# A change to a kernel

A Trainium2 kernel in raw Bass. Each change is traced through the code before it is run; then its result is given, and at the end why.

## The inputs

From the reference program:

~~~python
kernel_name = 'mk_cond_seq_d2_seqx_r8_16bda9'
~~~

The reference program's inputs, by name, type and shape:

~~~text
x: float32 [4, 256, 256]
cond_2048: float32 [4, 256]
pos_BxS: int32 [4, 256]
mask_1x1xSxS_ff0: float32 [1, 1, 256, 256]
mask_Bx1xSxS_bf1: bool [4, 1, 256, 256]
L0_cond_Wqkv: float32 [768, 256]
L0_cond_q_bias: float32 [256]
L0_cond_v_bias: float32 [256]
L0_cond_scale_mul_log: float32 [1, 16, 1, 1]
L0_cond_Wproj: float32 [256, 256]
L0_cond_bproj: float32 [256]
L0_cond_Wada: float32 [1536, 256]
L0_cond_bada: float32 [1536]
L0_cond_Wfc1: float32 [1024, 256]
L0_cond_bfc1: float32 [1024]
L0_cond_Wfc2: float32 [256, 1024]
L0_cond_bfc2: float32 [256]
L1_cond_norm_w: float32 [256, 256]
L1_cond_qkv_w: float32 [768, 256]
L1_cond_scale: float32 [4]
L1_cond_out_w: float32 [256, 256]
~~~

## The kernel

This version passes the check below. Parts that the changes do not touch are left out, as marked.

~~~python
from contextlib import ExitStack
import numpy as np
import concourse.bass as bass
from concourse import mybir
F32 = mybir.dt.float32
F32R = mybir.dt.float32r
BF16 = mybir.dt.bfloat16
I32 = mybir.dt.int32
ALU = mybir.AluOpType
ACT = mybir.ActivationFunctionType
AX = mybir.AxisListType
P = 128
B, L, C = 4, 256, 256
NT = B * L // P
TB = L // P
FC = C // P
H0, D0 = 16, C // 16
PAIRS = H0 // 2
SLOT = 64
H1, D1 = 4, C // 4
HID = 4 * C
HC = HID // P
LN_EPS = 1e-6
LOG100 = float(np.log(np.float32(100.0)))
NEG = -1e30
RING = 3
R_PF, R_SML, R_SC = 0, 512, 528
R_END = 532
FILL = 2
ORDER = [(name, *map(int, filter(None, rest.split(".")))) for name, _, rest in (word.partition(":") for word in """
busy:0 busy:1 const_sel const_v busy:2 busy:3 silu qkv_bias busy:4 busy:5 busy:6 busy:7 busy:8 stats0:0 norm0:0
split_wqkv0:0 ada split_wqkv0:1 split0:0 normed0:0 busy:9 busy:10 busy:11 busy:12 head_scales key_scales
stats0:1 stats0:2 norm0:1 busy:13 busy:14 busy:15 const_stack busy:16 qk0:0.0 qk0:0.1 normed0:1 sums0:0 split0:1
ada_rest square0:0.0 square0:0.1 busy:17 root0:0 stats0:3 square0:1.0 square0:1.1 hi0:0.0 hi0:0.1 bias_count
v0:0 v0:1 norm0:2 busy:18 unit0:0.0 unit0:0.1 flag qk0:1.0 lo0:0.0 qk0:1.1 lo0:0.1 normed0:2 gamma_rows
turnq0:0.0 turnq0:0.1 turnk0:0.0 turnk0:0.1 gamma:0 gamma:1 sums0:1 split0:2 norm0:3 max0:0.0 max0:0.1 max0:0.2
max0:0.3 hi0:1.0 max0:0.4 hi0:1.1 unit0:1.0 unit0:1.1 max0:0.5 root0:1 lo0:1.0 lo0:1.1 qk0:2.0 normed0:3 qk0:2.1
max0:0.6 sums0:2 turnk0:1.0 turnk0:1.1 max0:0.7 neg0:0 turnq0:1.0 turnq0:1.1 shift0:0 split0:3 square0:2.0
square0:2.1 split_wproj gamma:2 gamma:3 max0:1.0 busy:19 score0:0.0 max0:1.1 score0:0.1 max0:1.2 score0:0.2
root0:2 score0:0.3 max0:1.3 value0:0.0 max0:1.4 unit0:2.0 unit0:2.1 score0:0.4 score0:0.5 hi0:2.0 qk0:3.0
qk0:3.1 max0:1.5 score0:0.6 take0:0.0 value0:0.1 max0:1.6 lo0:2.0 score0:0.7 hi0:2.1 v0:2 max0:1.7 value0:0.2
turnq0:2.0 value0:0.3 neg0:1 take0:0.1 lo0:2.1 shift0:1 out0:0.0 turnq0:2.1 turnk0:2.0 turnk0:2.1 xbias0:0 mask
sums0:3 out0:0.1 score0:1.0 score0:1.1 max0:2.0 max0:2.1 score0:1.2 score0:1.3 max0:2.2 value0:1.0 max0:2.3
unit0:3.0 heads0:0 value0:1.1 square0:3.0 square0:3.1 take0:1.0 max0:2.4 score0:1.4 score0:1.5 max0:2.5 max0:2.6
root0:3 score0:1.6 xbias1:0 max0:2.7 unit0:3.1 score0:1.7 xbias0:1 hi0:3.0 hi0:3.1 neg0:2 value0:1.2 value0:1.3
lo0:3.0 lo0:3.1 shift0:2 turnq0:3.0 turnq0:3.1 heads0_lo:0 proj0:0 stats1:0 turnk0:3.0 turnk0:3.1 take0:1.1
out0:1.0 score0:2.0 score0:2.1 max0:3.0 max0:3.1 score0:2.2 score0:2.3 split_w1 max0:3.2 value0:2.0 max0:3.3
# ... lines 48 to 68 left out
FIRST_SCORE = min(i for i, step in enumerate(ORDER) if step[0] == "max0")
# ... lines 70 to 86 left out
        return [(("qk", tiles[i]), "act")]
# ... lines 88 to 90 left out
        return [((name[4] + "T", tiles[i], u), "act") for u in range(2)]
# ... lines 92 to 116 left out
class Ring:
    def __init__(self, order):
        self.number, self.emptied = {}, {}
        counts = {"dve": 0, "act": 0}
        for step in order:
            for key, engine in units_of(step):
                assert key not in self.number, key
                self.number[key] = len(self.number)
                counts[engine] += 1
                self.emptied[key] = (engine, counts[engine])
        self.keys = list(self.number)
def positions(order, kinds):
    out = {}
    for step in order:
        if step[0] in kinds:
            out[(kinds.index(step[0]), step[1])] = len(out)
    return out
def build(nc, x, wqkv, wproj, wada, wfc1, wfc2, wnorm, wqkv1, wout1, cols, rows, rope, bias, mask, out):
    ring_plan = Ring(ORDER)
    stat_no = positions(ORDER, ["stats0", "stats1", "stats2"])
    norm_keys = [key[1:] for key in ring_plan.keys if key[0] == "xT"]
    norm_no = {key: n for n, key in enumerate(norm_keys)}
    with ExitStack() as ctx:
        def sb(name, shape, dt=F32):
            return ctx.enter_context(nc.sbuf_tensor(name, shape, dt))
        def sem(name):
            return ctx.enter_context(nc.semaphore(name))
        xs = sb("xs", [P, NT, C])
# ... lines 145 to 151 left out
        stack = sb("stack", [P, TB, 2 * H0, SLOT], F32R)
# ... lines 153 to 155 left out
        vs = sb("vs", [P, 3, TB, H0, 32])
# ... lines 157 to 160 left out
        qk = sb("qk", [P, TB, 2 * C])
        qn = sb("qn", [P, TB, 2 * C])
        o_raw = sb("o_raw", [P, 2, 2 * L])
        o_tok = sb("o_tok", [P, TB, C])
        at_hi, at_lo = (sb(n, [P, FC, L], F32R) for n in ("at_hi", "at_lo"))
        row = sb("row", [P, R_END])
        col = sb("col", [P, 24])
        rope_sb = sb("rope_sb", [P, TB, 2, D1 // 2])
        bias_sb = sb("bias_sb", [P, TB, L])
        mask_add = sb("mask_add", [P, B, TB, L], BF16)
        ident = sb("ident", [P, P])
        ident_b = sb("ident_b", [P, P], BF16)
        ones = sb("ones", [P, 32])
        sel = sb("sel", [P, H1, P], F32R)
# ... lines 175 to 177 left out
        sm = sb("sm", [P, H0])
        sqs = sb("sqs", [P, 2 * H1])
        half_neg = sb("half_neg", [P, TB])
        half_pos = sb("half_pos", [P, H1])
        bnst = sb("bnst", [P, 3, B, TB, 6])
        mv = sb("mv", [P, 3, B, TB, 2])
        ve = sb("ve", [P, 3, B, TB])
        rstd = sb("rstd", [P, 3, B, TB])
        zero_col = sb("zero_col", [P, 1])
        ss = sb("ss", [P, TB, 2 * H0])
        rn = sb("rn", [P, TB, 2 * H0])
        nt = sb("nt", [P, TB, 2 * H0])
# ... lines 190 to 193 left out
        sums1 = sb("sums1", [P, 2, H1])
        inv1 = sb("inv1", [P, 2, H1])
        cnt = sb("cnt", [P, 1])
        qvb = sb("qvb", [P, 2 * C], F32R)
        two_ones = sb("two_ones", [P, P], F32R)
        sign = sb("sign", [P, 2])
        flag = sb("flag", [1, 1], I32)
# ... lines 201 to 206 left out
        sel_f = o_raw[:, 1, :].rearrange("p (h n) -> p h n", h=H1)
# ... lines 208 to 213 left out
        rope_b = stage_a[:, 1024:2048].rearrange("p (t n) -> p t n", t=2)
# ... lines 215 to 227 left out
        psx = ctx.enter_context(nc.psum_tensor("psx", [P, 2, 2, TB, L], F32))
        ring = ctx.enter_context(nc.psum_tensor("ring", [P, RING, 512], F32))
        pv = ctx.enter_context(nc.psum_tensor("pv", [P, 512], F32))
# ... lines 231 to 236 left out
        qvb_zero, qvb_hi, qvb_ready = sem("q_v_bias_zero"), sem("q_v_bias_hi"), sem("q_v_bias_ready")
        mask_ready = sem("mask_ready")
        const_ready = sem("const_ready")
        ring_full = sem("ring_full")
        ring_dve, ring_act = sem("ring_emptied_by_vector"), sem("ring_emptied_by_scalar")
        silu_exp, silu_ready, silu2_ready = sem("silu_exp"), sem("silu_ready"), sem("silu_twice_ready")
        rows_hi, rows_ready = sem("gamma_rows_added"), sem("gamma_rows_ready")
        sml_min = sem("scale_mul_log_clamped")
        mod_ready = sem("mod_ready")
        scales_ready = sem("scales_ready")
        flag_ready = sem("flag_ready")
        w_hi, w_lo_d, w_lo_p = sem("weights_hi"), sem("weights_lo_vector"), sem("weights_lo_pool")
        xb_ready = sem("x_bias_ready")
        x2_ready, x2b_ready, x3_ready = sem("x2_ready"), sem("x2_bias_ready"), sem("x3_ready")
        stats_ready, rstd_ready = sem("stats_ready"), sem("rstd_ready")
        xh_ready, xmt_ready, xm_ready = sem("xh_ready"), sem("xmt_ready"), sem("xm_ready")
        sq_ready, seed_ready, rn_ready = sem("sq_ready"), sem("seed_ready"), sem("rn_ready")
        qn_ready, stk_hi, stk_lo = sem("qn_ready"), sem("stack_hi"), sem("stack_lo")
        stk_hi_first = sem("stack_hi_first")
# ... lines 256 to 264 left out
        dve_step, pool_step = sem("vector_step"), sem("pool_step")
        block = ctx.enter_context(nc.Block())
        def full(key):
            return ring_full, ring_plan.number[key] + 1
        def emptied(key):
            engine, value = ring_plan.emptied[key]
            return (ring_dve if engine == "dve" else ring_act), value
        def bank(key):
            return ring[:, ring_plan.number[key] % RING, :]
        def previous_in_bank(key):
            n = ring_plan.number[key] - RING
            return ring_plan.keys[n] if n >= 0 else None
        def stepper(eng, s):
            count = [0]
            def step(ins):
                count[0] += 1
                ins.then_inc(s, 1)
                eng.wait_ge(s, count[0])
            return step
        def last_matmul_of_norm(kind, b):
            return [("v", b), ("f1", b, HC // 2 - 1), ("v1", b)][kind]
# ... lines 286 to 288 left out
            def load_x(b):
                sp.dma_start(xs[:, TB * b:TB * b + TB, :].rearrange("p t n -> p (t n)"), x[b]).then_inc(s_x[b], 16)
# ... lines 291 to 308 left out
            def shift_rows(b):
                sp.wait_ge(*emptied(("shT", b)))
                for par in range(2):
                    sp.dma_start(qstk[SLOT * par + 48:SLOT * par + 50, b % 2, :, :].bitcast(F32),
                                 shs[2 * PAIRS * par:2 * PAIRS * (par + 1), :]).then_inc(shift_in, 16)
# ... lines 314 to 333 left out
        def _(pool):
# ... lines 335 to 347 left out
            def rstd_of(kind, b):
                pool.wait_ge(stats_ready, stat_no[(kind, b)] + 1)
                g.tensor_tensor(rstd[:, kind, b, :], ve[:, kind, b, :], half_neg[:, 0:TB], ALU.pow)\
                 .then_inc(rstd_ready, 1)
            def inverse_root(seeded, b, n):
                pool.wait_ge(seeded, b + 1)
                y, x_, t = rn[:, :, 0:n], ss[:, :, 0:n], nt[:, :, 0:n]
                for _ in range(3):
                    step(g.tensor_tensor(t, x_, y, ALU.mult))
                    step(g.tensor_tensor(t, t, y, ALU.mult))
                    step(g.tensor_scalar(t, t, -0.5, 1.5, ALU.mult, ALU.add))
                    step(g.tensor_tensor(y, y, t, ALU.mult))
            for step_ in ORDER:
                name, b = step_[0], step_[1] if len(step_) > 1 else None
                i_ = step_[2] if len(step_) > 2 else None
                if name == "const_stack":
                    step(g.memset(stack[:, :, :, 48:64].bitcast(F32), 0.0))
                    g.memset(stack[:, :, H0:2 * H0, 48:50].bitcast(F32), 1.0).then_inc(const_ready, 1)
                if name == "const_v":
                    step(g.memset(vs[:, :, :, :, 16:32], 0.0))
                    g.memset(vs[:, :, :, :, 16:17], 1.0).then_inc(const_ready, 1)
                if name == "const_sel":
                    step(g.memset(sel_f, 0.0))
                    for j in range(2):
                        step(g.affine_select(out=sel_f, in_=sel_f, compare_op=ALU.not_equal,
                                             fill=1.0, base=-H1 * j, pattern=[[-1, H1], [0, P]],
                                             channel_multiplier=1))
                    g.tensor_copy(sel[:, :, :], sel_f).then_inc(const_ready, 1)
                if name == "mask":
                    pool.wait_ge(s_mask, 16)
                    g.tensor_scalar(mask_add[:, :, :, :], mask_u8, -1.0, -NEG, ALU.add, ALU.mult)\
                     .then_inc(mask_ready, 1)
                if name in ("stats0", "stats1", "stats2"):
                    rstd_of(int(name[-1]), b)
                if name == "square0":
                    t = TB * b + i_
                    pool.wait_ge(*emptied(("qk", t)))
                    if t >= TB:
                        pool.wait_ge(stk_hi, t - TB + 1)
                        pool.wait_ge(stk_lo, t - TB + 1)
                    g.tensor_tensor(qn[:, t % TB, :], qk[:, t % TB, :], qk[:, t % TB, :], ALU.mult)\
                     .then_inc(sq_ready, 1)
                if name == "root0":
                    inverse_root(seed_ready, b, 2 * H0)
                    if b == 0:
                        pool.wait_ge(scales_ready, 1)
                    g.tensor_tensor(rn[:, :, 0:H0], rn[:, :, 0:H0], sm[:, :].unsqueeze(1).to_broadcast([P, TB, H0]),
                                    ALU.mult).then_inc(rn_ready, 1)
                if name == "xbias0":
                    tiles = slice(TB * b, TB * b + TB)
                    pool.wait_ge(*emptied(("gam", b)))
                    pool.wait_ge(xh_ready, norm_no[(0, b)] + 1)
                    if b >= 1:
                        pool.wait_ge(x2b_ready, b)
                    step(g.tensor_tensor(term, gam[:, b, 0:C], row[:, R_PF:R_PF + C], ALU.mult))
                    g.tensor_tensor(xs[:, tiles, :], xs[:, tiles, :], term.unsqueeze(1).to_broadcast([P, TB, C]),
                                    ALU.add).then_inc(xb_ready, 1)
                if name == "xbias1":
                    tiles = slice(TB * b, TB * b + TB)
# ... lines 407 to 456 left out
        def _(act):
            a = nc.scalar
            def split_hi(s, amount, dst, src):
                act.wait_ge(s, amount)
                a.activation(dst, src, ACT.Copy).then_inc(w_hi, 1)
# ... lines 462 to 481 left out
            def exps(n, free):
                act.wait_ge(s_full, n + 1)
                if free:
                    act.wait_ge(pv_full, free)
                a.activation(ps[:, n % 4], psx[:, n % 2], ACT.Exp).then_inc(exp_done, 1)
            def take_heads(key, read_before):
                act.wait_ge(*full(key))
                act.wait_ge(*full(read_before))
                src = bank(key).rearrange("p (f n) -> p f n", f=FC)
                a.activation(at[:, :, :], src, ACT.Copy)
                a.activation(at_hi[:, :, :], src, ACT.Copy).then_inc(ring_act, 1)
            def take_o(b, u):
                k = 2 * b + u
                act.wait_ge(pv_full, 4 * b + 2 * u + 2)
                if k >= 2:
                    act.wait_ge(*full(("oT", (k - 2) // 2, k % 2)))
                else:
                    act.wait_ge(const_ready, 4)
                    act.wait_ge(flag_ready, 1)
                    act.wait_ge(rows_ready, 1)
                a.activation(o_raw[:, k % 2, :], pv[:, :], ACT.Copy).then_inc(pv_taken, 1)
            for step_ in ORDER:
                name, b = step_[0], step_[1] if len(step_) > 1 else None
                i_ = step_[2] if len(step_) > 2 else None
                if name == "silu":
                    act.wait_ge(s_col, 16)
                    a.activation(silu[:, 0, :], col[:, 0:FC * B], ACT.Exp, scale=-1.0).then_inc(silu_exp, 1)
                if name == "qkv_bias":
                    act.wait_ge(s_qvb, 32)
                    a.activation(qvb_round.bitcast(F32R), qvb_twice, ACT.Copy).then_inc(qvb_hi, 1)
                if name == "head_scales":
                    act.wait_ge(sml_min, 1)
                    a.activation(sm[:, :], sm[:, :], ACT.Exp).then_inc(scales_ready, 1)
                if name == "split_wqkv0":
                    split_hi(s_wq, 16, wqkv_hi[:, b, :], stage_b[:, 3 * C * b:3 * C * (b + 1)])
                if name == "split_wproj":
                    split_hi(s_wp, 16, wp_hi[:, :, :], stage_b[:, FC * 3 * C:FC * 4 * C].rearrange("p (f n) -> p f n", f=FC))
                if name == "qk0":
                    t = TB * b + i_
                    act.wait_ge(*full(("qk", t)))
                    if t >= TB:
                        act.wait_ge(qn_ready, t - TB + 1)
                    a.activation(qk[:, t % TB, :], bank(("qk", t)), ACT.Copy).then_inc(ring_act, 1)
                if name == "v0":
                    act.wait_ge(*full(("v", b)))
                    if b >= 3:
                        act.wait_ge(pv_full, 4 * (b - 2))
                    if b == 0:
                        act.wait_ge(const_ready, 3)
                    for i in range(TB):
                        ins = a.activation(vs[:, b % 3, i, :, 0:D0],
                                           bank(("v", b))[:, i * C:(i + 1) * C].rearrange("p (a d) -> p a d", d=D0), ACT.Copy)
                    ins.then_inc(ring_act, 1)
                if name in ("normed0", "normed1", "normed2"):
                    modulate(int(name[-1]), b)
                if name == "gamma":
                    act.wait_ge(*full(("gam", b)))
                    if b == 0:
                        act.wait_ge(*full(("ada2",)))
                    a.activation(gam[:, b, :], bank(("gam", b)), ACT.Copy, scale=0.5).then_inc(ring_act, 1)
                if name == "hi0":
                    t = TB * b + i_
# ... lines 544 to 665 left out
        def _(pe):
            mm = nc.tensor.matmul
            def claim(key):
                before = previous_in_bank(key)
                if before is not None:
                    pe.wait_ge(*emptied(before))
                return bank(key)
            def three(dst, lhs, rhs, start, stop):
                mm(dst, lhs[0], rhs[0], start=start, stop=False)
                mm(dst, lhs[0], rhs[1], start=False, stop=False)
                return mm(dst, lhs[1], rhs[0], start=False, stop=stop)
            def transposes(dst, sources, idt=None):
                for i, src in enumerate(sources):
                    last = nc.tensor.transpose(dst[:, i * P:(i + 1) * P], src, ident[:, :])
                return last
            def adaptive(dst, chunks):
                for j in chunks:
                    for f in range(FC):
                        last = mm(dst[:, B * j:B * j + B], wada_sb[:, j // 2 % 2, f, j // 4, (j % 2) * P:(j % 2) * P + P],
                                  silu[:, 2, f * B:(f + 1) * B], start=(f == 0), stop=(f == FC - 1))
                return last
            def norm_transposed(kind, b):
                key = ("xT", kind, b)
                dst = claim(key)
                pe.wait_ge(xh_ready, norm_no[(kind, b)] + 1)
                transposes(dst, [xh[:, t, f * P:(f + 1) * P] for f in range(FC) for t in range(TB)])\
                    .then_inc(ring_full, 1)
            def operand(kind, b, f, tok):
                s = norm_no[(kind, b)] % 2
                return xm_hi[:, s, f, tok], xm_lo[:, s, f, tok]
# ... lines 696 to 708 left out
            def v_products(kind, b, key):
                dst = claim(key)
                pe.wait_ge(xm_ready, norm_no[(kind, b)] + 1)
                for i in range(TB):
                    tok = slice(i * P, i * P + P)
                    for f in range(FC):
                        if kind == 0 and f == 1:
                            mm(dst[:, i * C:(i + 1) * C], two_ones[:, :], qvb[:, C:2 * C], start=False, stop=False)
                        last = three(dst[:, i * C:(i + 1) * C], operand(kind, b, f, tok),
                                     (wqkv_hi[:, f, 2 * C:3 * C], wqkv_lo[:, f, 2 * C:3 * C]), f == 0, f == FC - 1)
                last.then_inc(ring_full, 1)
            def head_rows(par):
                return slice(SLOT * par, SLOT * par + SLOT)
# ... lines 722 to 738 left out
            def shift_transposed(b):
                dst = claim(("shT", b))
                pe.wait_ge(shp_ready, b + 1)
                for qc in range(TB):
                    last = nc.tensor.transpose(dst[0:4 * PAIRS, qc * P:(qc + 1) * P],
                                               shp[:, qc, :, :, :].rearrange("p a j h -> p (a j h)"), ident[:, :])
                last.then_inc(ring_full, 1)
# ... lines 746 to 762 left out
            def weighted_values(b, g):
                if g % 2 == 0 and (b or g):
                    pe.wait_ge(pv_taken, 2 * b + g // 2)
                pe.wait_ge(exp_done, PAIRS * b + 2 * g + 2)
                if g == 0:
                    pe.wait_ge(*emptied(("v", b)))
                    pe.wait_ge(const_ready, 3)
                cols_ = slice((g % 2) * L, (g % 2) * L + L)
                for kc in range(TB):
                    for i in range(4):
# ... lines 773 to 776 left out
            def output_token_major(b, u):
                key = ("oT", b, u)
                dst = claim(key)
                pe.wait_ge(pv_taken, 2 * b + u + 1)
                k = 2 * b + u
                transposes(dst, [o_raw[:, k % 2, i * P:(i + 1) * P] for i in range(4)]).then_inc(ring_full, 1)
            def heads_transposed(b, key, source):
                dst = claim(key)
                pe.wait_ge(*emptied(source))
                transposes(dst, [o_tok[:, t, f * P:(f + 1) * P] for f in range(FC) for t in range(TB)])\
                    .then_inc(ring_full, 1)
            def project(key, n, w):
                pe.wait_ge(at_ready, n + 1)
                dst = claim(key)
                for i in range(TB):
                    tok = slice(i * P, i * P + P)
                    for f in range(FC):
                        last = three(dst[:, i * C:(i + 1) * C], (at_hi[:, f, tok], at_lo[:, f, tok]),
                                     (w[0][:, f, :], w[1][:, f, :]), f == 0, f == FC - 1)
                last.then_inc(ring_full, 1)
            def keep_busy(count):
                for _ in range(count):
                    mm(psx[:, 0, 0], ident_b[:, :], ident_b[:, :].unsqueeze(1).to_broadcast([P, 4, P]),
                       start=True, stop=True)
            def walk(steps, with_bias):
                for step_ in steps:
# ... lines 803 to 833 left out
                    if name == "gamma":
                        dst = claim(("gam", b))
                        pe.wait_ge(rows_ready, 1)
                        if b == 0:
                            pe.wait_ge(const_ready, 4)
                        for part, stop in ((at_hi, False), (at_lo, True)):
                            last = mm(dst, sel[0:2 * B, b, :], part[0:2 * B, :, :].rearrange("p f n -> p (f n)"),
                                      start=not stop, stop=stop)
# ... lines 842 to 850 left out
                    if name in ("turnq0", "turnk0"):
# ... lines 852 to 854 left out
                        for u in range(2):
                            dst = claim((name[4] + "T", t, u))
                            if u == 0:
                                pe.wait_ge(stk_lo, t + 1)
                                pe.wait_ge(stk_hi, t + 1)
                            if (t, u) == (0, 0):
                                pe.wait_ge(const_ready, 2)
                            transposes(dst, [flat[:, base + (4 * u + i) * P:base + (4 * u + i + 1) * P]
                                             for i in range(4)]).then_inc(ring_full, 1)
                    if name == "max0":
# ... lines 865 to 966 left out
        def _(dve):
# ... lines 968 to 983 left out
            def split_lo(n, hi, lo, src):
                dve.wait_ge(w_hi, n)
                v.tensor_tensor(lo, src, hi, ALU.subtract).then_inc(w_lo_d, 1)
            def seed(b, n, least, seeded):
                y, x_, t = rn[:, :, 0:n], ss[:, :, 0:n], nt[:, :, 0:n]
                step(least)
                step(v.tensor_scalar(t.bitcast(I32), x_.bitcast(I32), 1, None, ALU.logical_shift_right))
                v.tensor_scalar(y.bitcast(I32), t.bitcast(I32), -1.0, float(0x5f3759df), ALU.mult, ALU.add)\
                 .then_inc(seeded, 1)
            def statistics(kind, b, src):
                for i in range(TB):
                    step(v.bn_stats(bnst[:, kind, b, i, :], src[:, TB * b + i, :]))
                for i in range(TB):
                    step(v.bn_aggr(mv[:, kind, b, i, :], bnst[:, kind, b, i, :]))
                if kind < 2:
                    v.tensor_scalar(ve[:, kind, b, :], mv[:, kind, b, :, 1], LN_EPS, None, ALU.add).then_inc(stats_ready, 1)
                else:
                    step(v.tensor_tensor(ve[:, kind, b, :], mv[:, kind, b, :, 0], mv[:, kind, b, :, 0], ALU.mult))
                    v.scalar_tensor_tensor(ve[:, kind, b, :], ve[:, kind, b, :], LN_EPS, mv[:, kind, b, :, 1],
                                           ALU.add, ALU.add).then_inc(stats_ready, 1)
            def normalise(kind, b, src):
                n = norm_no[(kind, b)]
                dve.wait_ge(rstd_ready, stat_no[(kind, b)] + 1)
                if n >= 1:
                    dve.wait_ge(*full(("xT",) + norm_at[n - 1]))
                for i in range(TB):
                    mean = mv[:, kind, b, i, 0:1] if kind < 2 else zero_col[:, :]
                    ins = v.tensor_scalar(xh[:, i, :], src[:, TB * b + i, :], mean, rstd[:, kind, b, i:i + 1],
                                          ALU.subtract, ALU.mult)
                ins.then_inc(xh_ready, 1)
            def split_norm(kind, b):
                n = norm_no[(kind, b)]
                dve.wait_ge(*emptied(("xT", kind, b)))
                if n >= 2:
                    dve.wait_ge(*full(last_matmul_of_norm(*norm_at[n - 2])))
                step(v.tensor_copy(xm_hi[:, n % 2], xmt[:, :, :]))
                v.tensor_tensor(xm_lo[:, n % 2], xmt[:, :, :], xm_hi[:, n % 2], ALU.subtract).then_inc(xm_ready, 1)
            def row_max(b, p, par):
                key = ("mx", b, p, par)
                dve.wait_ge(*full(key))
                if b >= 1 and (p, par) == (0, 0):
                    dve.wait_ge(shp_ready, b)
                v.tensor_reduce(nm[:, :, par, p], bank(key).rearrange("p (q n) -> p q n", q=TB), AX.X, ALU.max,
                                negate=True).then_inc(ring_dve, 1)
# ... lines 1028 to 1045 left out
            def negative_max(m):
                dve.wait_ge(*emptied(("mx", m, PAIRS - 1, 1)))
                if m >= 1:
                    dve.wait_ge(*full(("shT", m - 1)))
                step(v.tensor_copy(shp[:, :, :, 0, :].bitcast(F32R), nm[:, :, :, :]))
                v.tensor_tensor(shp[:, :, :, 1, :].bitcast(F32R), nm[:, :, :, :], shp[:, :, :, 0, :], ALU.subtract)\
                 .then_inc(shp_ready, 1)
            def shift_rows(m):
                dve.wait_ge(*full(("shT", m)))
                if m >= 1:
                    dve.wait_ge(shift_in, 32 * m)
                v.tensor_copy(shs, bank(("shT", m))[0:4 * PAIRS, 0:L]).then_inc(ring_dve, 1)
            def split_heads(key):
                dve.wait_ge(*emptied(key))
                v.tensor_tensor(at_lo[:, :, :], at[:, :, :], at_hi[:, :, :], ALU.subtract)\
                 .then_inc(at_ready, 1)
            for step_ in ORDER:
# ... lines 1063 to 1104 left out
                    v.tensor_copy(flag[:, :], bank(("flag",))[0:1, 0:1]).then_inc(ring_dve, 1)
# ... lines 1106 to 1123 left out
                if name == "sums0":
                    if b >= 1:
                        dve.wait_ge(rn_ready, b)
                    for t in tiles:
                        dve.wait_ge(sq_ready, t + 1)
                        ins = v.tensor_reduce(ss[:, t % TB, :], qn[:, t % TB, :].rearrange("p (h d) -> p h d", d=D0),
                                          AX.X, ALU.add)
                    step(ins)
                    if b >= 1:
                        dve.wait_ge(qn_ready, TB * b)
                    seed(b, 2 * H0, v.tensor_scalar(ss[:, :, :], ss[:, :, :], 1e-24, None, ALU.max), seed_ready)
                if name == "unit0":
                    t = TB * b + i_
                    dve.wait_ge(rn_ready, b + 1)
                    v.tensor_tensor(qn[:, t % TB, :].rearrange("p (h d) -> p h d", d=D0),
                                    qk[:, t % TB, :].rearrange("p (h d) -> p h d", d=D0),
# ... lines 1140 to 1174 left out
                if name == "gelu":
                    n = (HC // 2) * b + i_
                    dve.wait_ge(h_hi_ready, n + 1)
                    v.tensor_tensor(h_lo[b % 2][:, 2 * i_:2 * i_ + 2, :],
                                    gelu_u[:, n % 4, :].rearrange("p (a n) -> p a n", a=2),
                                    h_hi[b % 2][:, 2 * i_:2 * i_ + 2, :], ALU.subtract).then_inc(h_lo_ready, 1)
                if name == "fc2":
                    dve.wait_ge(*full(("f2", b)))
# ... lines 1183 to 1185 left out
                    v.tensor_tensor(x2[:, batch, :], bank(("f2", b)).rearrange("p (t n) -> p t n", t=TB), gam2, ALU.mult)\
                     .then_inc(ring_dve, 1)
                    dve.wait_ge(*emptied(("f2", b)))
                    v.tensor_tensor(xs[:, batch, :], x2[:, batch, :], xs[:, batch, :], ALU.add).then_inc(x3_ready, 1)
                if name == "stats2":
                    dve.wait_ge(x3_ready, b + 1)
                    statistics(2, b, xs)
                if name == "rsums1":
                    if b >= 1:
                        dve.wait_ge(rn1_ready, b)
# ... lines 1196 to 1203 left out
                         seed1_ready)
                if name == "rope":
                    t = TB * b + i_
                    x_ = qk[:, t % TB, :].rearrange("p (g d) -> p g d", d=D1 // 2)
                    bb = rope_b[:, t % 2, :].rearrange("p (g d) -> p g d", d=D1 // 2)
                    if t == 0:
                        dve.wait_ge(s_rope, 16)
                        dve.wait_ge(w_lo_p, 3)
                        dve.wait_ge(w_hi, 6)
                    dve.wait_ge(*emptied(("qk1", t)))
                    step(v.tensor_tensor(bb, x_, rope_sb[:, t % TB, 1:2, :].to_broadcast([P, 4 * H1, D1 // 2]), ALU.mult))
                    dve.wait_ge(cos_done, t + 1)
                    a4 = rope_a[:, t % 2, :].rearrange("p (h s d) -> p h s d", s=2, d=D1 // 2)
                    b4 = rope_b[:, t % 2, :].rearrange("p (h s d) -> p h s d", s=2, d=D1 // 2)
                    r4 = qn[:, t % TB, :].rearrange("p (h s d) -> p h s d", s=2, d=D1 // 2)
                    v.tensor_tensor(r4[:, :, 0, :], a4[:, :, 0, :], b4[:, :, 1, :], ALU.subtract)
                    step(v.tensor_tensor(r4[:, :, 1, :], a4[:, :, 1, :], b4[:, :, 0, :], ALU.add))
                    dve.wait_ge(rn1_ready, b + 1)
                    r = qn[:, t % TB, :].rearrange("p (h d) -> p h d", d=D1)
                    v.tensor_tensor(r, r, rn[:, t % TB, 0:2 * H1].unsqueeze(2).to_broadcast([P, 2 * H1, D1]), ALU.mult)\
# ... lines 1224 to 1263 left out
_INS = ["x", "wqkv", "wproj", "wada", "wfc1", "wfc2", "wnorm", "wqkv1", "wout1", "cols", "rows", "rope", "bias", "mask"]
def kernel(x, cond_2048, pos_BxS, mask_1x1xSxS_ff0, mask_Bx1xSxS_bf1, L0_cond_Wqkv, L0_cond_q_bias, L0_cond_v_bias,
# ... lines 1266 to 1269 left out
    def arr(a):
        return np.asarray(a)
    def columns(a, n):
        return arr(a).reshape(n, P).T
    cond = arr(cond_2048)
    cols = np.concatenate([cond.reshape(B, FC, P).transpose(2, 1, 0).reshape(P, FC * B),
                           columns(arr(L0_cond_bada)[2 * C:], 8), columns(L0_cond_bfc1, HC)], axis=1)
    rows = np.concatenate([arr(L0_cond_q_bias), arr(L0_cond_v_bias), arr(L0_cond_bproj), arr(L0_cond_bfc2),
                           arr(L0_cond_scale_mul_log).reshape(-1), arr(L1_cond_scale), arr(L0_cond_bada)[:2 * C]])[None, :]
    def by_partition(a):
        a = arr(a)
        return a.reshape(-1, P, a.shape[1]).transpose(1, 0, 2).reshape(P, -1)
# ... lines 1282 to 1284 left out
    half = D1 // 2
    inv_freq = (np.float32(1.0) / np.float32(10000.0) ** (np.arange(half, dtype=np.float32) / np.float32(half)))
    theta = np.arange(L, dtype=np.float32)[:, None] * inv_freq.astype(np.float32)[None, :]
    rope = np.stack([np.cos(theta), np.sin(theta)], axis=1).astype(np.float32)
    given = {
        "x": arr(x).reshape(B, TB, P, C).transpose(0, 2, 1, 3).reshape(B, P, TB * C),
        "wqkv": by_partition(arr(L0_cond_Wqkv).T), "wproj": by_partition(arr(L0_cond_Wproj).T), "wada": wada,
        "wfc1": by_partition(arr(L0_cond_Wfc1).T), "wfc2": by_partition(arr(L0_cond_Wfc2).T),
        "wnorm": by_partition(arr(L1_cond_norm_w).T), "wqkv1": by_partition(arr(L1_cond_qkv_w).T),
        "wout1": by_partition(arr(L1_cond_out_w).T), "cols": cols, "rows": rows, "rope": by_partition(rope.reshape(L, D1)),
        "bias": by_partition(arr(mask_1x1xSxS_ff0).reshape(L, L)),
        "mask": arr(mask_Bx1xSxS_bf1).reshape(B * TB, P, L).view(np.uint8).transpose(1, 0, 2).reshape(P, -1),
    }
    nc = _bacc.Bacc("TRN2", target_bir_lowering=False, num_devices=1)
    arrays, args = {}, []
    for name in _INS:
        a = np.ascontiguousarray(given[name])
        arrays[f"in_{name}"] = a
        args.append(nc.dram_tensor(f"in_{name}", a.shape, mybir.dt.from_np(a.dtype), kind="ExternalInput").ap())
    out = nc.dram_tensor("out_0", (B, P, TB * C), F32, kind="ExternalOutput").ap()
# ... lines 1305 to 1308 left out
~~~

## The check

Each version is built for the chip and then run in the instruction-level simulator with its race detector on. The run must end, and the outputs must be finite and agree with the reference within bounds. A version can fail by a data race, a semaphore race, a deadlock, NaN or inf, wrong values, a read of memory that it has not written, or a refusal by the build. The simulator fills memory that was never written with NaN and refuses most reads of bytes that still belong to an earlier tile.

## Change 1, to the kernel above

~~~diff
--- before.py
+++ after.py
@@ -31,17 +31,16 @@
 busy:0 busy:1 const_sel const_v busy:2 busy:3 silu qkv_bias busy:4 busy:5 busy:6 busy:7 busy:8 stats0:0 norm0:0
 split_wqkv0:0 ada split_wqkv0:1 split0:0 normed0:0 busy:9 busy:10 busy:11 busy:12 head_scales key_scales
 stats0:1 stats0:2 norm0:1 busy:13 busy:14 busy:15 const_stack busy:16 qk0:0.0 qk0:0.1 normed0:1 sums0:0 split0:1
-ada_rest square0:0.0 square0:0.1 busy:17 root0:0 stats0:3 square0:1.0 square0:1.1 hi0:0.0 hi0:0.1 bias_count
-v0:0 v0:1 norm0:2 busy:18 unit0:0.0 unit0:0.1 flag qk0:1.0 lo0:0.0 qk0:1.1 lo0:0.1 normed0:2 gamma_rows
-turnq0:0.0 turnq0:0.1 turnk0:0.0 turnk0:0.1 gamma:0 gamma:1 sums0:1 split0:2 norm0:3 max0:0.0 max0:0.1 max0:0.2
-max0:0.3 hi0:1.0 max0:0.4 hi0:1.1 unit0:1.0 unit0:1.1 max0:0.5 root0:1 lo0:1.0 lo0:1.1 qk0:2.0 normed0:3 qk0:2.1
-max0:0.6 sums0:2 turnk0:1.0 turnk0:1.1 max0:0.7 neg0:0 turnq0:1.0 turnq0:1.1 shift0:0 split0:3 square0:2.0
-square0:2.1 split_wproj gamma:2 gamma:3 max0:1.0 busy:19 score0:0.0 max0:1.1 score0:0.1 max0:1.2 score0:0.2
-root0:2 score0:0.3 max0:1.3 value0:0.0 max0:1.4 unit0:2.0 unit0:2.1 score0:0.4 score0:0.5 hi0:2.0 qk0:3.0
-qk0:3.1 max0:1.5 score0:0.6 take0:0.0 value0:0.1 max0:1.6 lo0:2.0 score0:0.7 hi0:2.1 v0:2 max0:1.7 value0:0.2
-turnq0:2.0 value0:0.3 neg0:1 take0:0.1 lo0:2.1 shift0:1 out0:0.0 turnq0:2.1 turnk0:2.0 turnk0:2.1 xbias0:0 mask
-sums0:3 out0:0.1 score0:1.0 score0:1.1 max0:2.0 max0:2.1 score0:1.2 score0:1.3 max0:2.2 value0:1.0 max0:2.3
-unit0:3.0 heads0:0 value0:1.1 square0:3.0 square0:3.1 take0:1.0 max0:2.4 score0:1.4 score0:1.5 max0:2.5 max0:2.6
+ada_rest busy:17 root0:0 stats0:3 hi0:0.0 hi0:0.1 bias_count v0:0 v0:1 norm0:2 busy:18 unit0:0.0 unit0:0.1 flag
+qk0:1.0 lo0:0.0 qk0:1.1 lo0:0.1 normed0:2 gamma_rows turnq0:0.0 turnq0:0.1 turnk0:0.0 turnk0:0.1 gamma:0 gamma:1
+sums0:1 split0:2 norm0:3 max0:0.0 max0:0.1 max0:0.2 max0:0.3 hi0:1.0 max0:0.4 hi0:1.1 unit0:1.0 unit0:1.1
+max0:0.5 root0:1 lo0:1.0 lo0:1.1 qk0:2.0 normed0:3 qk0:2.1 max0:0.6 sums0:2 turnk0:1.0 turnk0:1.1 max0:0.7
+neg0:0 turnq0:1.0 turnq0:1.1 shift0:0 split0:3 split_wproj gamma:2 gamma:3 max0:1.0 busy:19 score0:0.0 max0:1.1
+score0:0.1 max0:1.2 score0:0.2 root0:2 score0:0.3 max0:1.3 value0:0.0 max0:1.4 unit0:2.0 unit0:2.1 score0:0.4
+score0:0.5 hi0:2.0 qk0:3.0 qk0:3.1 max0:1.5 score0:0.6 take0:0.0 value0:0.1 max0:1.6 lo0:2.0 score0:0.7 hi0:2.1
+v0:2 max0:1.7 value0:0.2 turnq0:2.0 value0:0.3 neg0:1 take0:0.1 lo0:2.1 shift0:1 out0:0.0 turnq0:2.1 turnk0:2.0
+turnk0:2.1 xbias0:0 mask sums0:3 out0:0.1 score0:1.0 score0:1.1 max0:2.0 max0:2.1 score0:1.2 score0:1.3 max0:2.2
+value0:1.0 max0:2.3 unit0:3.0 heads0:0 value0:1.1 take0:1.0 max0:2.4 score0:1.4 score0:1.5 max0:2.5 max0:2.6
 root0:3 score0:1.6 xbias1:0 max0:2.7 unit0:3.1 score0:1.7 xbias0:1 hi0:3.0 hi0:3.1 neg0:2 value0:1.2 value0:1.3
 lo0:3.0 lo0:3.1 shift0:2 turnq0:3.0 turnq0:3.1 heads0_lo:0 proj0:0 stats1:0 turnk0:3.0 turnk0:3.1 take0:1.1
 out0:1.0 score0:2.0 score0:2.1 max0:3.0 max0:3.1 score0:2.2 score0:2.3 split_w1 max0:3.2 value0:2.0 max0:3.3
@@ -133,7 +132,7 @@
     return out
 def build(nc, x, wqkv, wproj, wada, wfc1, wfc2, wnorm, wqkv1, wout1, cols, rows, rope, bias, mask, out):
     ring_plan = Ring(ORDER)
-    stat_no = positions(ORDER, ["stats0", "stats1", "stats2"])
+    stat_no = positions(ORDER, ["stats0", "stats1"])
     norm_keys = [key[1:] for key in ring_plan.keys if key[0] == "xT"]
     norm_no = {key: n for n, key in enumerate(norm_keys)}
     with ExitStack() as ctx:
@@ -165,7 +164,7 @@
         at_hi, at_lo = (sb(n, [P, FC, L], F32R) for n in ("at_hi", "at_lo"))
         row = sb("row", [P, R_END])
         col = sb("col", [P, 24])
-        rope_sb = sb("rope_sb", [P, TB, 2, D1 // 2])
+        rope_sb = sb("rope_sb", [P, TB, 3, D1 // 2])
         bias_sb = sb("bias_sb", [P, TB, L])
         mask_add = sb("mask_add", [P, B, TB, L], BF16)
         ident = sb("ident", [P, P])
@@ -194,6 +193,7 @@
         sums1 = sb("sums1", [P, 2, H1])
         inv1 = sb("inv1", [P, 2, H1])
         cnt = sb("cnt", [P, 1])
+        sq0 = sb("sq0", [P, TB, 2 * C])
         qvb = sb("qvb", [P, 2 * C], F32R)
         two_ones = sb("two_ones", [P, P], F32R)
         sign = sb("sign", [P, 2])
@@ -249,6 +249,7 @@
         xb_ready = sem("x_bias_ready")
         x2_ready, x2b_ready, x3_ready = sem("x2_ready"), sem("x2_bias_ready"), sem("x3_ready")
         stats_ready, rstd_ready = sem("stats_ready"), sem("rstd_ready")
+        ms_ready, rrms_ready = sem("mean_square_ready"), sem("inverse_rms_ready")
         xh_ready, xmt_ready, xm_ready = sem("xh_ready"), sem("xmt_ready"), sem("xm_ready")
         sq_ready, seed_ready, rn_ready = sem("sq_ready"), sem("seed_ready"), sem("rn_ready")
         qn_ready, stk_hi, stk_lo = sem("qn_ready"), sem("stack_hi"), sem("stack_lo")
@@ -377,20 +378,14 @@
                     pool.wait_ge(s_mask, 16)
                     g.tensor_scalar(mask_add[:, :, :, :], mask_u8, -1.0, -NEG, ALU.add, ALU.mult)\
                      .then_inc(mask_ready, 1)
-                if name in ("stats0", "stats1", "stats2"):
+                if name in ("stats0", "stats1"):
                     rstd_of(int(name[-1]), b)
-                if name == "square0":
-                    t = TB * b + i_
-                    pool.wait_ge(*emptied(("qk", t)))
-                    if t >= TB:
-                        pool.wait_ge(stk_hi, t - TB + 1)
-                        pool.wait_ge(stk_lo, t - TB + 1)
-                    g.tensor_tensor(qn[:, t % TB, :], qk[:, t % TB, :], qk[:, t % TB, :], ALU.mult)\
-                     .then_inc(sq_ready, 1)
-                if name == "root0":
+                if name == "stats2":
+                    pool.wait_ge(ms_ready, b + 1)
+                    step(g.tensor_scalar(ve[:, 2, b, :], mv[:, 2, b, :, 0], 1.0, LN_EPS, ALU.mult, ALU.add))
+                    g.tensor_tensor(rstd[:, 2, b, :], ve[:, 2, b, :], half_neg[:, 0:TB], ALU.pow).then_inc(rrms_ready, 1)
+                if name == "root0" and b >= 1:
                     inverse_root(seed_ready, b, 2 * H0)
-                    if b == 0:
-                        pool.wait_ge(scales_ready, 1)
                     g.tensor_tensor(rn[:, :, 0:H0], rn[:, :, 0:H0], sm[:, :].unsqueeze(1).to_broadcast([P, TB, H0]),
                                     ALU.mult).then_inc(rn_ready, 1)
                 if name == "xbias0":
@@ -503,6 +498,16 @@
             for step_ in ORDER:
                 name, b = step_[0], step_[1] if len(step_) > 1 else None
                 i_ = step_[2] if len(step_) > 2 else None
+                if name == "stats2":
+                    act.wait_ge(x3_ready, b + 1)
+                    if b >= 1:
+                        act.wait_ge(ms_ready, b)
+                    else:
+                        act.wait_ge(seed_ready, B)
+                    for i in range(TB):
+                        ins = a.activation(sq0[:, 0, i * C:(i + 1) * C], xs[:, TB * b + i, :], ACT.Square, scale=1.0 / 16.0,
+                                           accum_out=mv[:, 2, b, i, 0:1])
+                    ins.then_inc(ms_ready, 1)
                 if name == "silu":
                     act.wait_ge(s_col, 16)
                     a.activation(silu[:, 0, :], col[:, 0:FC * B], ACT.Exp, scale=-1.0).then_inc(silu_exp, 1)
@@ -519,6 +524,9 @@
                 if name == "qk0":
                     t = TB * b + i_
                     act.wait_ge(*full(("qk", t)))
+                    if t >= TB:
+                        act.wait_ge(seed_ready, b)
+                    a.activation(sq0[:, t % TB, :], bank(("qk", t)), ACT.Square).then_inc(sq_ready, 1)
                     if t >= TB:
                         act.wait_ge(qn_ready, t - TB + 1)
                     a.activation(qk[:, t % TB, :], bank(("qk", t)), ACT.Copy).then_inc(ring_act, 1)
@@ -995,15 +1003,13 @@
                     step(v.bn_stats(bnst[:, kind, b, i, :], src[:, TB * b + i, :]))
                 for i in range(TB):
                     step(v.bn_aggr(mv[:, kind, b, i, :], bnst[:, kind, b, i, :]))
-                if kind < 2:
-                    v.tensor_scalar(ve[:, kind, b, :], mv[:, kind, b, :, 1], LN_EPS, None, ALU.add).then_inc(stats_ready, 1)
-                else:
-                    step(v.tensor_tensor(ve[:, kind, b, :], mv[:, kind, b, :, 0], mv[:, kind, b, :, 0], ALU.mult))
-                    v.scalar_tensor_tensor(ve[:, kind, b, :], ve[:, kind, b, :], LN_EPS, mv[:, kind, b, :, 1],
-                                           ALU.add, ALU.add).then_inc(stats_ready, 1)
+                v.tensor_scalar(ve[:, kind, b, :], mv[:, kind, b, :, 1], LN_EPS, None, ALU.add).then_inc(stats_ready, 1)
             def normalise(kind, b, src):
                 n = norm_no[(kind, b)]
-                dve.wait_ge(rstd_ready, stat_no[(kind, b)] + 1)
+                if kind == 2:
+                    dve.wait_ge(rrms_ready, b + 1)
+                else:
+                    dve.wait_ge(rstd_ready, stat_no[(kind, b)] + 1)
                 if n >= 1:
                     dve.wait_ge(*full(("xT",) + norm_at[n - 1]))
                 for i in range(TB):
@@ -1126,12 +1132,21 @@
                         dve.wait_ge(rn_ready, b)
                     for t in tiles:
                         dve.wait_ge(sq_ready, t + 1)
-                        ins = v.tensor_reduce(ss[:, t % TB, :], qn[:, t % TB, :].rearrange("p (h d) -> p h d", d=D0),
+                        ins = v.tensor_reduce(ss[:, t % TB, :], sq0[:, t % TB, :].rearrange("p (h d) -> p h d", d=D0),
                                           AX.X, ALU.add)
                     step(ins)
                     if b >= 1:
                         dve.wait_ge(qn_ready, TB * b)
                     seed(b, 2 * H0, v.tensor_scalar(ss[:, :, :], ss[:, :, :], 1e-24, None, ALU.max), seed_ready)
+                if name == "root0" and b == 0:
+                    dve.wait_ge(seed_ready, 1)
+                    for _ in range(3):
+                        step(v.tensor_tensor(nt[:, :, :], ss[:, :, :], rn[:, :, :], ALU.mult))
+                        step(v.scalar_tensor_tensor(nt[:, :, :], nt[:, :, :], -0.5, rn[:, :, :], ALU.mult, ALU.mult))
+                        step(v.scalar_tensor_tensor(rn[:, :, :], nt[:, :, :], 1.5, rn[:, :, :], ALU.add, ALU.mult))
+                    dve.wait_ge(scales_ready, 1)
+                    v.tensor_tensor(rn[:, :, 0:H0], rn[:, :, 0:H0], sm[:, :].unsqueeze(1).to_broadcast([P, TB, H0]),
+                                    ALU.mult).then_inc(rn_ready, 1)
                 if name == "unit0":
                     t = TB * b + i_
                     dve.wait_ge(rn_ready, b + 1)
@@ -1187,9 +1202,6 @@
                      .then_inc(ring_dve, 1)
                     dve.wait_ge(*emptied(("f2", b)))
                     v.tensor_tensor(xs[:, batch, :], x2[:, batch, :], xs[:, batch, :], ALU.add).then_inc(x3_ready, 1)
-                if name == "stats2":
-                    dve.wait_ge(x3_ready, b + 1)
-                    statistics(2, b, xs)
                 if name == "rsums1":
                     if b >= 1:
                         dve.wait_ge(rn1_ready, b)
@@ -1204,20 +1216,20 @@
                          seed1_ready)
                 if name == "rope":
                     t = TB * b + i_
-                    x_ = qk[:, t % TB, :].rearrange("p (g d) -> p g d", d=D1 // 2)
-                    bb = rope_b[:, t % 2, :].rearrange("p (g d) -> p g d", d=D1 // 2)
+                    x_ = qk[:, t % TB, :].rearrange("p (h d) -> p h d", d=D1)
+                    bb = rope_b[:, t % 2, :].rearrange("p (h d) -> p h d", d=D1)
                     if t == 0:
                         dve.wait_ge(s_rope, 16)
                         dve.wait_ge(w_lo_p, 3)
                         dve.wait_ge(w_hi, 6)
                     dve.wait_ge(*emptied(("qk1", t)))
-                    step(v.tensor_tensor(bb, x_, rope_sb[:, t % TB, 1:2, :].to_broadcast([P, 4 * H1, D1 // 2]), ALU.mult))
+                    sin = rope_sb[:, t % TB, 1:3, :].rearrange("p s d -> p (s d)").unsqueeze(1)
+                    step(v.tensor_tensor(bb, x_, sin.to_broadcast([P, 2 * H1, D1]), ALU.mult))
                     dve.wait_ge(cos_done, t + 1)
                     a4 = rope_a[:, t % 2, :].rearrange("p (h s d) -> p h s d", s=2, d=D1 // 2)
                     b4 = rope_b[:, t % 2, :].rearrange("p (h s d) -> p h s d", s=2, d=D1 // 2)
                     r4 = qn[:, t % TB, :].rearrange("p (h s d) -> p h s d", s=2, d=D1 // 2)
-                    v.tensor_tensor(r4[:, :, 0, :], a4[:, :, 0, :], b4[:, :, 1, :], ALU.subtract)
-                    step(v.tensor_tensor(r4[:, :, 1, :], a4[:, :, 1, :], b4[:, :, 0, :], ALU.add))
+                    step(v.tensor_tensor(r4, a4, b4[:, :, ::-1, :], ALU.add))
                     dve.wait_ge(rn1_ready, b + 1)
                     r = qn[:, t % TB, :].rearrange("p (h d) -> p h d", d=D1)
                     v.tensor_tensor(r, r, rn[:, t % TB, 0:2 * H1].unsqueeze(2).to_broadcast([P, 2 * H1, D1]), ALU.mult)\
@@ -1285,13 +1297,13 @@
     half = D1 // 2
     inv_freq = (np.float32(1.0) / np.float32(10000.0) ** (np.arange(half, dtype=np.float32) / np.float32(half)))
     theta = np.arange(L, dtype=np.float32)[:, None] * inv_freq.astype(np.float32)[None, :]
-    rope = np.stack([np.cos(theta), np.sin(theta)], axis=1).astype(np.float32)
+    rope = np.stack([np.cos(theta), np.sin(theta), -np.sin(theta)], axis=1).astype(np.float32)
     given = {
         "x": arr(x).reshape(B, TB, P, C).transpose(0, 2, 1, 3).reshape(B, P, TB * C),
         "wqkv": by_partition(arr(L0_cond_Wqkv).T), "wproj": by_partition(arr(L0_cond_Wproj).T), "wada": wada,
         "wfc1": by_partition(arr(L0_cond_Wfc1).T), "wfc2": by_partition(arr(L0_cond_Wfc2).T),
         "wnorm": by_partition(arr(L1_cond_norm_w).T), "wqkv1": by_partition(arr(L1_cond_qkv_w).T),
-        "wout1": by_partition(arr(L1_cond_out_w).T), "cols": cols, "rows": rows, "rope": by_partition(rope.reshape(L, D1)),
+        "wout1": by_partition(arr(L1_cond_out_w).T), "cols": cols, "rows": rows, "rope": by_partition(rope.reshape(L, 3 * D1 // 2)),
         "bias": by_partition(arr(mask_1x1xSxS_ff0).reshape(L, L)),
         "mask": arr(mask_Bx1xSxS_bf1).reshape(B * TB, P, L).view(np.uint8).transpose(1, 0, 2).reshape(P, -1),
     }
~~~

### Trace

1. Diff in order.
 - ORDER loses the eight `square0` words and nothing else.
 - `stat_no` covers kinds 0 and 1 only.
 - `rope_sb` grows from 2 to 3 rows of 32 per tile (+256 bytes per partition).
 - `sq0` is new: [P, 2, 512] fp32, 4096 bytes per partition. Semaphores `ms_ready` and `rrms_ready` are new.
 - Pool loses `square0` (with its waits on emptied `qk`, `stk_hi`, `stk_lo`), gets a new `stats2`, and runs `root0` only for b >= 1, without `scales_ready`.
 - ScalarE gains `stats2` (Square with `accum_out` into `mv`) and a Square in `qk0`.
 - VectorE: kind 2 leaves `statistics`; `normalise` waits on `rrms_ready`; `sums0` reads `sq0`; `root0:0` is added; `stats2` goes; `rope` becomes two wide ops.
 - Host: `rope` gains a -sin row and is reshaped to 96 columns.

2. Counters after the kind 2 removal. `stats_ready` is raised once per remaining `statistics` call and `rstd_ready` once per `rstd_of`, both walking the same ORDER. `stat_no` numbers exactly those steps. Kind 2 uses `rrms_ready, b + 1`, raised once per b, so no visible lookup of `stat_no[(2, b)]` remains.

3. Is `sq0` written before it is read, and not overwritten early? Square of t raises `sq_ready`; `sums0` waits `sq_ready, t + 1` before reducing `sq0[:, t % TB, :]`. For t = 2 and 3 ScalarE first waits `seed_ready, 1`. VectorE raises that in `seed(0)`, after `step(ins)` on the reductions. For t = 6 and 7 it waits 3, raised in `sums0:2`, which ORDER places before `qk0:3.0`. Read and reuse are both ordered.

4. Does the second PSUM read lose its bank? Square and Copy of t both precede the `ring_act` increment, which sits on the Copy. ScalarE is strict FIFO, and PE's `claim` waits for that count, so the bank stays held for both reads.

5. Can `unit0` read `qk` before the Copy? `square0` used to wait for emptied `qk`, and `sq_ready` now fires on the Square, ahead of the Copy. `unit0` itself waits only `rn_ready, b + 1`, so other waits must carry this.
 - b = 0: `split0:1` precedes `unit0:0.0` on VectorE and waits emptied ("xT",0,1). ScalarE's `normed0:1` follows `qk0:0.1`, and the counts on `ring_act` are cumulative. `units_of` is partly left out, but ScalarE's `modulate` does the step.
 - b = 1: `split0:2` plays the same part after `normed0:2`, which follows `qk0:1.1`.
 - b = 2: `normed0:3` precedes `qk0:2.1`, so `split0:3` is not enough. After `qk0:2.1` come two mx keys and four kT keys. Claiming the third key onward waits for emptied ("qk",5), because RING = 3. VectorE's `max0:0.7` then waits `full` of a later key, before `unit0:2.0`.
 - b = 3: `max0:1.6` is several ring keys after `qk0:3.1` and before `unit0:3.0`.
 
 Every batch therefore has a chain from the Copy to the read.

6. `square0` also carried `stk_hi` and `stk_lo` waits that protected `qn` from being overwritten while the split of the previous batch read it. Does `unit0` now overwrite `qn` early? `hi0:2.1` stands after `qk0:3.1` on ScalarE, so `sq_ready` does not cover it. PE's `turnq0`/`turnk0` wait `stk_lo, t + 1` and `stk_hi, t + 1`. For b = 3, the turns of t = 5 wait for 6, and PE reaches `max0:2.0` only afterwards. VectorE's `row_max` there waits `full`, and it precedes `unit0:3.0`. For b = 2, `max0:1.0` follows the turns of t = 3 (count 4). For b = 1, `max0:0.0` follows the turns of t = 1 (count 2). The lost waits are covered by printed lines.

7. `root0:0` on VectorE. `seed_ready, 1` covers the seed in `rn`. Each round gives nt = ss·rn, then -0.5·nt·rn, then (nt + 1.5)·rn, the same Newton step as Pool's. Each op is followed by a `step` wait, which the Trainium skill requires for a same-engine read after write. `scales_ready` precedes the read of `sm`. K columns 16 to 31 are left unscaled, as in Pool's version.

8. Two engines now raise `rn_ready`. Can they mix? VectorE raises it to 1. `sums0:1` waits for 1 before its seed raises `seed_ready` to 2, and Pool's `root0:1` starts only on 2. `sums0:2` waits for 2 before the next seed, so the increments are strictly alternated with the waits. The same chain brings the `sm` write to Pool, whose dropped `scales_ready` wait is thereby replaced.

9. `stats2` on ScalarE. `x3_ready, b + 1` covers `xs`; for b = 0, `seed_ready, 4` proves the last reduction of `sq0` is done; for b = 1 to 3, `ms_ready, b` covers the scratch reuse. The columns i = 0 (0..255) and i = 1 (256..511) are disjoint. Scale 1/16 makes the sum over 256 of x²/256, the mean square. `accum_out` goes to `mv[:, 2, b, i, 0:1]`, [P, 1] in SBUF. `ms_ready` sits on the second ACTIVATE, and FIFO covers the first. Pool adds `LN_EPS`, steps, raises to -0.5, then raises `rrms_ready`. Old kind 2 computed var + mean² + eps, the same quantity. No later write to `xs` overtakes this read if it follows `normalise`, which waits for that chain.

10. Deadlock: `stats2:b` must follow `fc2:b` in ORDER, since VectorE formerly waited there for its own `x3_ready`. ScalarE's wait at that point is thus met by an earlier step. `qk0` waits for earlier `sums0` steps, and those wait for earlier `qk0`, `unit0` and `root0` steps. The dependencies named here run backwards in ORDER, and no cycle was found among the printed lines.

11. `rope` values. `sin` is [P, 1, 64] holding sin then -sin, broadcast to [P, 8, 64]; `x_` is [P, 8, 64]. So b[0] = x0·sin and b[1] = -x1·sin. With `b4[:, :, ::-1, :]`, r0 = a0 - x1·sin and r1 = a1 + x0·sin, matching the two removed ops. The reversed operand has free counts 8, 2, 32 with steps 64, -32, 1: three free dims, all within the tensor. The skill reports that VectorE reads a backward step correctly. Whether the slicing accepts `::-1` is builder behaviour. Host width 2·96 = 192 equals the tile's 2·3·32; the loading line is left out.

12. Space grows by 4352 bytes per partition; the total cannot be formed from the printed lines. Two more semaphores are small against the 256 on the core, of which some are reserved.

13. No fault is established. The riskiest access is `unit0` touching `qk` and `qn` after `square0`'s waits vanished; `row_max`'s `dve.wait_ge(*full(key))`, behind PE's `claim` and its `stk_hi`/`stk_lo` waits, closes it for later batches, and `split_norm`'s emptied wait closes the early `qk` reads. The forecast is a pass, with residual doubt on SBUF space and the reversed slice.

Verdict before the run: it passes the check (chance of passing: 83 in 100).

### Result

The version failed with a data race.

~~~text
RaceCondition: Single-core race (core 0)
READ(stack) without proper synchronization with prior op WRITE(stack) which is Pool instruction #26, but this READ is only synchronized with Pool instructions through #25.
Prior Instruction I-142 :  PL Memset out=[dt.float32@stack_set+48:[[4096, 128], [64, 64], [1, 16]]] mode=Const constant=0  update:S[pool_step]++1
Current Instruction I-1265 :  PE Matmult wait:S[const_ready]>=2 out=[dt.float32@ring_set+512:[[1536, 128], [1, 128]]] in=[dt.float32@ident_set:[[128, 128], [1, 128]], dt.float32@stack_set:[[4096, 128], [1, 128]]] start_tensor_calc=True stop_tensor_calc=True is_transpose=True tile_size=(128, 128) tile_position=(0, 0) 
~~~

## Trying a fix

PE transposes `stack` after `const_ready` >= 2, but Pool instruction #26, the zero memset of columns 48 to 63 in `const_stack`, is not covered: PE is synchronized through #25 only. Pool walks `const_sel`, `const_v`, `const_stack`. With likely one left-out increment before the loop, these raise `const_ready` to 2, 3 and 4, so count 2 proves only `sel`. Formerly `square0`, issued on Pool after `const_stack`, and `root0:0` carried both memsets through `sq_ready` and `rn_ready` to `unit0`, the splits and PE. The change moved both steps off Pool and exposed the stale count. The turn must wait for `const_stack` itself, hence 4; restoring a Pool step would undo the change. The printed waits for 3 (`vs`) and 4 (`sel`, `o_raw`) already match this order.

~~~diff
--- before.py
+++ after.py
@@ -867,5 +867,5 @@
                                 pe.wait_ge(stk_hi, t + 1)
                             if (t, u) == (0, 0):
-                                pe.wait_ge(const_ready, 2)
+                                pe.wait_ge(const_ready, 4)
                             transposes(dst, [flat[:, base + (4 * u + i) * P:base + (4 * u + i + 1) * P]
                                              for i in range(4)]).then_inc(ring_full, 1)
~~~

Count 4 comes from the second memset of `const_stack`, and `step` has already waited for the first, so both are ordered before the transposes. No new deadlock arises: Pool reaches `const_stack` without the turns, and `gamma:0` on PE already waits for 4. The risk is the left-out increment: if two precede the loop, 4 means only `const_v`. Another dependency once carried by `square0` may also still be hidden. A pass is the likelier outcome. Chance of passing: 84 in 100.

The patched version passed the check.

The pass confirms that a wait for 4 orders both `const_stack` memsets before the transposes; the patched version was not run on a chip. The patch cures the fault and keeps the change. It gives up a start of the turns before `const_stack` ends, which was the fault. The one increment before the loop was a guess at left-out lines. "already match this order" is wrong for `sel` and for `o_raw`, part of which `const_sel` writes as `sel_f`: by that count `const_sel` gives 2, so the waits for 4 in `gamma` and `take_o` suffice but exceed it.

## Why change 1 failed

The deciding rule, that engines order only through semaphores, is stated by the Trainium skill's architecture page. A wait on a shared counter therefore proves only the writes behind the increments it must have counted. Before the change the threshold was just as stale, and later Pool work on the path to PE protected the read. A chip could transpose unset columns; whether timing would expose it is not run.

The trace in hindsight. No step visited `const_ready`. Step 6 ended "The lost waits are covered by printed lines", and step 8 treated the move of `root0:0` as a matter of `rn_ready` counts. Both followed waits that the removed Pool instructions carried. Neither asked what their increments had ordered for PE: every earlier Pool write.

The printed code sufficed to suspect the pair, though parts of Pool's walk are left out. With `square0` and `root0:0` gone from Pool, `stats0:3` is the next printed Pool step after `const_stack` that raises a semaphore used here, and `norm0:3`, which waits for it, comes after `turnq0:0.0`.

Step 13's "No fault is established" and its choice of `unit0` as riskiest access therefore missed the pair. The ordering arguments of steps 5 and 6 for `qk` and `qn` agree with the printed lines, and the patched version passed without touching them.

To carry over. When a change moves work off an engine, list the earlier writes of that engine that the moved instructions' semaphores were ordering for others. Then check each remaining wait on a shared counter against the real order of its increments.
